# A change to a kernel

A Trainium2 kernel in raw Bass. Each change is traced through the code before it is run; then its result is given, and at the end why.

## The inputs

From the reference program:

~~~python
kernel_name = 'mk_lm_tower_d1_tok_ids768_r4_d7879d'
~~~

The reference program's inputs, by name, type and shape:

~~~text
x: int32 [8, 256]
L0_tok_emb_table: float32 [50257, 64]
L0_tok_spos0: float32 [3, 64]
L0_tok_spos1: float32 [3, 64]
L0_attn_gamma_in: float32 [192]
L0_attn_beta_in: float32 [192]
L0_attn_W_in: float32 [192, 768]
L0_attn_conv_w: float32 [384, 3]
L0_attn_conv_b: float32 [384]
L0_attn_x_proj_w: float32 [2, 384, 44]
L0_attn_dt_w: float32 [2, 12, 384]
L0_attn_dt_b: float32 [2, 384]
L0_attn_A_log: float32 [2, 384, 16]
L0_attn_D_skip: float32 [2, 384]
L0_attn_merge_w: float32 [2]
L0_attn_gamma_out: float32 [384]
L0_attn_beta_out: float32 [384]
L0_attn_W_out: float32 [384, 192]
L0_ffn_router_w: float32 [8, 192]
L0_ffn_probe_w: float32 [24, 192]
L0_ffn_router_emb: float32 [8, 24]
L0_ffn_fatigue: float32 [8]
L0_ffn_energy: float32 [8]
L0_ffn_w_fast1: float32 [8, 192, 768]
L0_ffn_w_slow1: float32 [8, 192, 768]
L0_ffn_h_fast1: float32 [8, 192, 768]
L0_ffn_m_gate1: float32 [8]
L0_ffn_b1: float32 [8, 768]
L0_ffn_w_fast2: float32 [8, 768, 192]
L0_ffn_w_slow2: float32 [8, 768, 192]
L0_ffn_h_fast2: float32 [8, 768, 192]
L0_ffn_m_gate2: float32 [8]
L0_ffn_b2: float32 [8, 192]
~~~

## The kernel

This version passes the check below. Parts that the changes do not touch are left out, as marked.

~~~python
import concourse.bass as bass
from concourse import mybir
from contextlib import ExitStack
FP32 = mybir.dt.float32
BF16 = mybir.dt.bfloat16
I32 = mybir.dt.int32
U32 = mybir.dt.uint32
ALU = mybir.AluOpType
ACT = mybir.ActivationFunctionType
AX = mybir.AxisListType
P = 128
BATCH, SEQ = 8, 256
TOK = BATCH * SEQ
TILES = TOK // P
SUB = 64
NPOS = 3
C = 192
KT, KC = 2, C // 2
DI = 384
DB = DI // P
NS = 16
RANK = 12
GT = 512
NG = TOK // GT
TG = GT // P
SG = GT // SEQ
# ... lines 27 to 32 stand in the diff
CH_CONV, CH_CB, CH_DTB, CH_ALOG, CH_D = 0, 3, 4, 6, 38
CH = 40
SHIFT = P.bit_length() - 1
# ... lines 36 to 42 stand in the diff
    def __init__(self, eng, sem, base=0):
        self.eng, self.sem, self.base, self.n = eng, sem, base, 0
# ... lines 45 to 47 left out
    def wait(self):
        self.eng.wait_ge(self.sem, self.base + self.n)
    def then(self, ins):
        self(ins)
        self.wait()
def build(nc, tok, emb, spos, pos, chan, w_in, gb_in, xproj, dt_w, gb_out, w_out, merge, w_route, emb_t,
          energy, fatigue, gates12, b1, b2, wf1, ws1, hf1, wf2, ws2, hf2, gates_dram, b_rows, x_rows, y_rows, out):
    ctx = ExitStack()
    with ctx:
        def sb(name, shape, dt=FP32):
            return ctx.enter_context(nc.sbuf_tensor(name, shape, dt))
        def sem(name):
            return ctx.enter_context(nc.semaphore(name))
        tok_sb = sb("tok_sb", [P, TILES], I32)
        ident = sb("ident", [P, P])
        pick = sb("pick", [96, 32], BF16)
        chan_sb = sb("chan_sb", [P, DB, CH])
        neg_a = sb("neg_a", [P, DB, 2, NS])
        d_merged = sb("d_merged", [P, DB])
        skip = sb("skip", [P, DB, P])
        gb_in_sb = sb("gb_in_sb", [KC, KT, 2])
        merge_sb = sb("merge_sb", [P, 2])
        w_route_sb = sb("w_route_sb", [KC, KT, RC])
        emb_t_sb = sb("emb_t_sb", [DR, E])
# ... lines 72 to 76 left out
        ones = sb("ones", [P, P])
        iota_e = sb("iota_e", [P, E])
        iota_i = sb("iota_i", [P, E], I32)
        iota_p = sb("iota_p", [P, P])
        iota_pi = sb("iota_pi", [P, P], I32)
        before = sb("before", [P, P])
        row_ii = sb("row_ii", [P, TOP, TILES], I32)
        row_lo_i = sb("row_lo_i", [P, TOP, TILES], I32)
        row_lo = sb("row_lo", [P, TOP, TILES])
        row_id = sb("row_id", [P, TOP, TILES])
        row_hi = sb("row_hi", [P, TOP, TILES])
        spare = sb("spare", [P, SLOTS])
        spare_i = sb("spare_i", [P, SLOTS], I32)
        ln_in = sb("ln_in", [P, TILES, C])
        ln_flat = ln_in[:].rearrange("p a b -> p (a b)")
        resid = sb("resid", [P, TILES, C])
        stats = sb("stats", [P, TILES, 6])
        mv = sb("mv", [P, TILES, 2])
        rs = sb("rs", [P, TILES])
        mv2 = sb("mv2", [P, TILES, 2])
        rs2 = sb("rs2", [P, TILES])
        nt1 = sb("nt1", [P, TILES])
        nt2 = sb("nt2", [P, TILES])
        gain = sb("gain", [P, E])
        gain_r = sb("gain_r", [P, E])
        gain_p = sb("gain_p", [P, E])
        gain_1 = sb("gain_1", [P, E])
        bias_e = sb("bias_e", [P, E])
        emb_sq = sb("emb_sq", [DR, E])
        ARENA = 41984
        arena = sb("arena", [P, ARENA])
        used = [0]
        def cut(shape, dt=FP32, parts=P):
            n = 1
            for s in shape:
                n *= s
            words = n if dt != BF16 else n // 2
            assert used[0] + words <= ARENA, used[0]
            v = arena[0:parts, used[0]:used[0] + words]
            used[0] += words
            if dt != FP32:
                v = v.bitcast(dt)
            if len(shape) == 2:
                v = v.rearrange("p (a b) -> p a b", b=shape[1])
            if len(shape) == 3:
                v = v.rearrange("p (a b c) -> p a b c", b=shape[1], c=shape[2])
            if len(shape) == 4:
                v = v.rearrange("p (a b c d) -> p a b c d", b=shape[1], c=shape[2], d=shape[3])
            return v
# ... lines 126 to 128 left out
        dt_all = [[cut([DB, GT]) for _ in range(2)] for _ in range(NG)]
        c_all = cut([NG, GT], BF16, parts=96)
        fronts = used[0]
        b_bc = [cut([QN, GT]) for _ in range(2)]
        decay = [[cut([QN, GT]) for _ in range(2)] for _ in range(2)]
        state = [cut([QN, GT]) for _ in range(DB)]
# ... lines 135 to 143 stand in the diff
        spos_sb = cut([2, NPOS, SUB])
        w_probe = cut([C], parts=DR)
# ... lines 146 to 150 left out
        rows = cut([TILES, SUB])
        sel_d = cut([TILES, 2, NPOS])
        sel_e = cut([TILES, 2, NPOS])
        sel_w = cut([TILES, 2, NPOS])
# ... lines 155 to 175 stand in the diff
        HOT_B, HOT_A = TOP * TILES * P // 2, TOP * TILES * SLOTS
# ... lines 177 to 180 left out
        w1 = cut([E, KT, H], parts=KC + 1)
# ... lines 182 to 188 left out
        w_out_sb = cut([DB, C])
# ... lines 190 to 197 left out
        LATE = E // 2
        used[0] = w1_at + LATE * KT * H
        gate_back = [cut([2, TG, DI]) for _ in range(2)]
        assert used[0] <= w2_at
        used[0] = w2_at + LATE * HB * C
        y_t = [cut([DB, GT]) for _ in range(2)]
        x_g = [cut([TG, C]) for _ in range(2)]
# ... lines 205 to 212 left out
        used[0] = tables
# ... lines 214 to 226 left out
        ps = ctx.enter_context(nc.psum_tensor("ps", [P, 8, 512], FP32))
        Y, BCAST = 0, 3
        y_ps = ps[:, Y:Y + DB, :].rearrange("p a b -> p (a b)")
# ... lines 230 to 236 stand in the diff
        a_step = sem("scalar_step")
        p_step = sem("pool_step")
        s_sel_d = sem("select_logits_ready")
        s_sel_e = sem("select_exp_ready")
        s_sel_w = sem("select_weights_ready")
        s_cp = sem("row_copied")
        s_mix1 = sem("second_mix_ready")
        s_ln = sem("variance_ready")
        s_rstd = sem("rstd_ready")
        s_lnin = sem("ln_in_ready")
        s_res = sem("resid_ready")
        s_nega = sem("decay_rate_exp_ready")
        s_xn = sem("xn_ready")
        s_xn_ps = sem("xn_transposed")
# ... lines 251 to 255 left out
        s_u = sem("u_ready")
        s_split = sem("bc_split_ready")
        s_dt_ps = sem("dt_product")
        s_pos = sem("softplus_pos_ready")
        s_e = sem("softplus_exp_ready")
        s_c = sem("softplus_corr_ready")
        s_rc = sem("softplus_pos_corrected")
        s_l = sem("softplus_log_ready")
# ... lines 264 to 266 left out
        s_gate_in = sem("gate_terms_ready")
        s_gate_st = [sem("gate_terms_stored_0"), sem("gate_terms_stored_1")]
        s_gate_ld = [sem("gate_terms_loaded_0"), sem("gate_terms_loaded_1")]
        s_b_st = [sem("b_rows_stored_0"), sem("b_rows_stored_1")]
        s_b_ld = [sem("b_forward_loaded"), sem("b_backward_loaded")]
        s_dt = sem("dt_ready")
        s_skip = sem("skip_diagonals_ready")
        s_w_out = sem("w_out_loaded")
# ... lines 275 to 278 left out
        s_rstd_y = sem("y_norm_rstd_ready")
        s_ln_y = sem("y_norm_variance_ready")
# ... lines 281 to 286 left out
        s_sum = sem("y_summed")
        s_yn = sem("y_normed")
# ... lines 289 to 291 left out
        s_xg = sem("x_g_ready")
# ... lines 293 to 295 left out
        s_r = sem("router_sums_kept")
        s_nrm = sem("norms_summed")
        s_nrm_r = sem("norms_rooted")
# ... lines 299 to 306 left out
        s_raw2 = sem("raw_second_weights_loaded")
        s_w1 = sem("first_weights_ready")
        s_w2 = sem("second_weights_ready")
        s_bias = sem("bias_row_loaded")
        s_xs = sem("expert_inputs_stored")
        s_hots = sem("hots_ready")
        s_cnt = sem("counts_product")
        s_place = sem("places_ready")
        s_held = sem("held_product")
# ... lines 316 to 332 left out
        s_esq = sem("embedding_squared")
        s_rset = sem("router_setup_product")
        s_wr = sem("router_weights_ready")
        s_store = sem("stored")
        s_passed = sem("waits_passed")
        FRONT_LOADS, PAR_LOADS = 2, 24
        DT_BANK = 2
        MUL0, SUM0 = DB, 2
# ... lines 341 to 344 left out
        def _(sp):
# ... lines 346 to 368 left out
            for g in range(NG):
                sp.wait_ge(s_lb, g + 1)
                for d in range(2):
                    sp.dma_start(b_rows[d, NS * g:NS * (g + 1), :], lb[g % 2][64 + NS * d:64 + NS * (d + 1), :]).then_inc(s_b_st[g % 2], 16)
            for i in range(2):
                sp.wait_ge(s_b_st[i], 32 * NG // 2)
            def load_b(G, d):
                sp.dma_start(b_bc[d].rearrange("p n t -> p (n t)"),
# ... lines 377 to 382 stand in the diff
                for d in range(2):
# ... lines 384 to 416 stand in the diff
                load_second(e)
            sp.wait_ge(s_o2, SLOTS)
            sp.wait_ge(s_scatter, 16 * SLOTS)
            for g in range(NG):
                sp.dma_start(y_back(g), y_rows[TOP * GT * g:TOP * GT * (g + 1), :].rearrange("(t p k) c -> p t (k c)", p=P, k=TOP)).then_inc(s_back[g], 16)
            for g in range(NG):
                sp.wait_ge(s_final, g + 1)
                sp.dma_start(out[GT * g:GT * (g + 1), :].rearrange("(t p) c -> p t c", p=P), resid[:, TG * g:TG * (g + 1), :]).then_inc(s_store, 16)
            sp.wait_ge(s_store, 16 * NG)
        @block.gpsimd
        def _(pool):
            g_ = nc.gpsimd
            st = Steps(pool, p_step)
# ... lines 430 to 436 stand in the diff
            g_.affine_select(out=ident[:], in_=ident[:], compare_op=ALU.not_equal, fill=1.0, base=0,
                             pattern=[[-1, P]], channel_multiplier=1).then_inc(s_ident, 1)
# ... lines 439 to 443 left out
            st(g_.iota(iota_pi[:], pattern=[[1, P]], base=0, channel_multiplier=0))
            st(g_.iota(row_ii[:], pattern=[[1, TOP], [TOP * P, TILES]], base=1, channel_multiplier=TOP))
            st(g_.iota(spare_i[:], pattern=[[P, SLOTS]], base=TOP * TOK + 1, channel_multiplier=1))
# ... lines 447 to 467 stand in the diff
                if g >= 2:
                    pool.wait_ge(s_gate_st[g % 2], 16)
                for i in range(2):
                    last = g_.tensor_tensor(gate_in[g % 2][:, i], sz[g % 2], gb_out_sb[:, i:i + 1, :].to_broadcast([P, TG, DI]), ALU.mult)
# ... lines 472 to 478 stand in the diff
                        d, blk = divmod(k, DB)
# ... lines 480 to 482 left out
                        pool.wait_ge(s_mul, PER_QUAD * G + k + 1)
                        g_.tensor_tensor(state[blk], dtu[d][:, blk:blk + 1, :].to_broadcast([P, QN, GT]),
                                         b_bc[d], ALU.mult).then_inc(s_in, 1)
            def combine(e):
                for raw, w, parts, row, loaded, made in ((raw1, w1, KC, 0, s_raw1, s_w1), (raw2, w2, P, 1, s_raw2, s_w2)):
                    f, s, h = (m.rearrange("p a b -> p (a b)") for m in raw)
                    n = w.shape[2] * w.shape[3]
                    flat = w.rearrange("p e a b -> p (e a b)")[0:parts]
                    pool.wait_ge(loaded, 48 * (e + 1))
                    st.then(g_.tensor_tensor(s, s, mg_sb[0:parts, row, e:e + 1].to_broadcast([parts, n]), ALU.mult))
                    st.then(g_.tensor_tensor(s, s, f, ALU.add))
                    g_.tensor_tensor(flat[:, n * e:n * (e + 1)], s, h, ALU.add).then_inc(made, 1)
            def gather(first, end):
                for s in range(first, end):
                    g_.indirect_dma_start(out=slot_rows[:, s, :], out_offset=None, in_=x_rows,
                                          in_offset=bass.IndirectOffsetOnAxis(ap=src_row[:, s:s + 1].bitcast(U32), axis=0)).then_inc(s_gather, 16)
            for e in range(LATE):
# ... lines 500 to 512 stand in the diff
                g_.indirect_dma_start(out=y_rows, out_offset=bass.IndirectOffsetOnAxis(ap=dst_row[:, s:s + 1].bitcast(U32), axis=0),
                                      in_=slot_rows[:, s, :], in_offset=None).then_inc(s_scatter, 16)
            pool.wait_ge(s_scatter, 16 * SLOTS)
        @block.vector
        def _(dve):
            v = nc.vector
            st = Steps(dve, v_step)
            v.memset(w_lb, 0.0)
# ... lines 521 to 549 stand in the diff
                st.wait()
                for t in range(n):
                    last = v.bn_aggr(m[:, t0 + t, :], stats[:, t0 + t, :])
                last.then_inc(done, 1)
            def newton(t0, n, m, root):
                var, r, a, b = m[:, t0:t0 + n, 1], root[:, t0:t0 + n], nt1[:, t0:t0 + n], nt2[:, t0:t0 + n]
                st.then(v.tensor_tensor(a, r, r, ALU.mult))
# ... lines 557 to 604 stand in the diff
                        dve.wait_ge(s_u, DB * (g - 2) + blk + 1)
                    cv = conv[g % 2][:, blk, :].rearrange("p (s t) -> p s t", t=SEQ)
                    bank = ps[:, 2 + blk, :]
                    xi = bank.rearrange("p (s t) -> p s t", t=SEQ)
                    st.then(v.tensor_scalar(conv[g % 2][:, blk, :], bank, chan_sb[:, blk, 1:2], chan_sb[:, blk, CH_CB:CH_CB + 1],
                                            ALU.mult, ALU.add))
                    st.then(v.scalar_tensor_tensor(cv[:, :, 1:SEQ], xi[:, :, 0:SEQ - 1], chan_sb[:, blk, 0:1],
# ... lines 612 to 619 stand in the diff
                st(v.tensor_copy(c_all[0:32, g, :], bank[0:32, :]))
                st.then(v.tensor_copy(c_hi, bank))
                st.then(v.tensor_tensor(c_rest, bank, c_hi, ALU.subtract))
                st(v.tensor_copy(c_all[32:64, g, :], c_rest[32:64, :]))
# ... lines 624 to 655 stand in the diff
            st.wait()
            dve.sem_inc(s_mul, MUL0)
            dve.sem_inc(s_scan, PER_QUAD)
# ... lines 659 to 687 left out
            for g in range(NG):
                if g + 1 < NG:
                    with dve.Fori(NQ * g, NQ * g + NQ - 1) as G:
                        quad(G)
                    quad(NQ * g + NQ - 1, following=g + 1)
                else:
# ... lines 694 to 704 stand in the diff
                    i = TG * g + t
                    st(v.scalar_tensor_tensor(y_all[g][:, t, :], y_all[g][:, t, :], mv[:, i, 0:1], gate_back[g % 2][:, 0, t, :],
                                              ALU.subtract, ALU.mult))
                st.wait()
                for t in range(TG):
                    i = TG * g + t
                    last = v.scalar_tensor_tensor(y_all[g][:, t, :], y_all[g][:, t, :], rs[:, i:i + 1], gate_back[g % 2][:, 1, t, :],
                                                  ALU.mult, ALU.add)
                last.then_inc(s_yn, 1)
            def add_layer(g):
                dve.wait_ge(s_o_ps, g + 1)
                part = resid[:, TG * g:TG * (g + 1), :]
                v.tensor_tensor(part.rearrange("p (a b) c -> p a (b c)", b=2), part.rearrange("p (a b) c -> p a (b c)", b=2),
                                ps[:, 3:5, 0:2 * C], ALU.add).then_inc(s_added, 1)
                dve.wait_ge(s_added, g + 1)
                moments(lambda t: resid[:, TG * g + t, :], TG * g, TG, mv2, s_ln2)
            def norm_x(g):
                dve.wait_ge(s_rstd2, g + 1)
                newton(TG * g, TG, mv2, rs2)
                if g >= 2:
                    dve.wait_ge(s_xg_ps, g - 1)
                    dve.wait_ge(s_xs, 16 * (g - 1))
                for t in range(TG):
# ... lines 728 to 738 stand in the diff
            dve.wait_ge(s_nrm, 1)
            st(v.tensor_reduce(rt_1["n2"][:], rt_sq, AX.X, ALU.add))
            st.wait()
            dve.sem_inc(s_nrm_r, 1)
            dve.wait_ge(s_nrm_r, 3)
            st(v.tensor_scalar(rt_1["m"][:], rt_1["n"][:], 1e-12, None, ALU.max))
            st(v.tensor_scalar(gain_r[:], gain[:], 1e-12, None, ALU.max))
            st.wait()
# ... lines 747 to 850 left out
            for g in range(NG):
# ... lines 852 to 854 left out
                for k in range(TOP):
# ... lines 856 to 861 left out
                    if k == 0:
                        st.wait()
                last.then_inc(s_final, 1)
        @block.scalar
# ... lines 866 to 882 stand in the diff
                act.wait_ge(s_xn_ps, g + 1)
                if g >= 2:
                    act.wait_ge(s_z, TG * (g - 1))
# ... lines 886 to 894 stand in the diff
                    a.activation(u_all[g][:, blk, :], conv[g % 2][:, blk, :], ACT.Silu).then_inc(s_u, 1)
                if g >= 2:
                    act.wait_ge(s_gate_in, g - 1)
                for t in range(TG):
                    n = TG * g + t
                    act.wait_ge(s_z, n + 1)
                    a.activation(sz[g % 2][:, t, :], ps[:, 5 + n % 3, 0:DI], ACT.Silu).then_inc(s_sz, 1)
            def keep_lb(g):
                act.wait_ge(s_lb_ps, g + 1)
                if g >= 2:
                    act.wait_ge(s_b_st[g % 2], 32)
                a.activation(lb[g % 2], ps[0:96, 0, :], ACT.Copy).then_inc(s_lb, 1)
            a.preload_act_table_set("natural_log_exp_and_others")
            keep_lb(0)
# ... lines 909 to 928 stand in the diff
                out_b = decay[d][blk % 2].rearrange("p n (s t) -> p n s t", t=SEQ)
                src = dt_all[g][d][:, blk, :].rearrange("p (s t) -> p s t", t=SEQ)
                lo, hi = (1, SEQ) if d == 0 else (0, SEQ - 1)
                for n in range(QN):
                    q = G - NQ * g
                    scale = neg_a[:, blk, d, bass.ds(q * QN + n, 1)]
                    last = a.activation(out_b[:, n, :, lo:hi], src[:, :, lo:hi], ACT.Exp, scale=scale)
                last.then_inc(s_decay, 1)
            def keep_y(g):
                act.wait_ge(s_sum, SUM0 + NQ * PER_QUAD * (g + 1))
                a.activation(y_all[g].rearrange("p t d -> p (t d)"), y_ps, ACT.Copy).then_inc(s_yv, 1)
            act.wait_ge(s_dt, 2 * NG)
            for g in range(NG):
# ... lines 942 to 944 left out
                        keep_y(g - 1)
# ... lines 946 to 963 stand in the diff
                    a.activation(x_g_t[(g - 1) % 2], ps[0:KC, 5:5 + KT, :], ACT.Copy).then_inc(s_xg_t, 1)
# ... lines 965 to 975 stand in the diff
                act.wait_ge(s_gt_ps, part + 1)
                a.activation(gate_t[:, GT * part:GT * (part + 1)], ps[0:E, 3 + part, :], ACT.Copy).then_inc(s_gt, 1)
            def copy_x(s, half):
# ... lines 979 to 981 left out
                a.activation(x_cur[half], slot_rows[:, bass.ds(s, 1), :].rearrange("p a c -> p (a c)"), ACT.Copy).then_inc(s_xc, 1)
# ... lines 983 to 1008 left out
        def _(pe):
            t_ = nc.tensor
            mm = t_.matmul
            def transpose(o, src, parts, start=True):
# ... lines 1013 to 1024 stand in the diff
                    for k in range(KT):
                        last = transpose(ps[0:KC, k, P * t:P * t + P], xn[g % 2][:, t, KC * k:KC * k + KC], P)
                last.then_inc(s_xn_ps, 1)
# ... lines 1028 to 1077 left out
            def add(k, G, opens=False):
                blk = k % DB
                pe.wait_ge(s_mul, PER_QUAD * G + k + 1 + MUL0)
                for n in range(QN):
                    for t in range(TG):
                        c = t * DB + blk
                        first = opens and n == 0 and (t == 0 or c // 4 != (c - DB) // 4)
# ... lines 1085 to 1104 left out
                add(4, G)
            pe.wait_ge(s_lb, NG)
# ... lines 1107 to 1112 stand in the diff
                with pe.Fori(NQ * g + 1, NQ * g + NQ - 1) as G:
                    quad(g, G)
                quad(g, NQ * g + NQ - 1, tiles=(2, 3))
# ... lines 1116 to 1121 stand in the diff
                    if g:
# ... lines 1123 to 1277 left out
    gates_dram = nc.dram_tensor("gates_dram", (NG, P, GATE_W), FP32, kind="Internal").ap()
    b_rows = nc.dram_tensor("b_rows", (2, NG * NS, GT), FP32, kind="Internal").ap()
    x_rows = nc.dram_tensor("x_rows", (TOK, C), FP32, kind="Internal").ap()
    y_rows = nc.dram_tensor("y_rows", (TOP * TOK + SLOTS * P, C), FP32, kind="Internal").ap()
    build(nc, gates_dram=gates_dram, b_rows=b_rows, x_rows=x_rows, y_rows=y_rows, out=out, **aps)
    r = run_bass_kernel_spmd(nc, [arrays], core_ids=[0])
    return r.results[0]["out"].reshape(BATCH, SEQ, C)
~~~

## The check

Each version is built for the chip and then run in the instruction-level simulator with its race detector on. The run must end, and the outputs must be finite and agree with the reference within bounds. A version can fail by a data race, a semaphore race, a deadlock, NaN or inf, wrong values, a read of memory that it has not written, or a refusal by the build. The simulator fills memory that was never written with NaN and refuses most reads of bytes that still belong to an earlier tile.

## Change 1, to the kernel above

~~~diff
--- before.py
+++ after.py
@@ -27,6 +27,8 @@
 NQ, QN = 4, 4
 E, H = 8, 768
 HB = H // P
+HT = TILES // 2
+SP = 3
 DR = 24
 RC = E + DR + 1 + E
 EPS = 1e-5
@@ -36,7 +38,7 @@
 PER_QUAD = 2 * DB
 TOP = 2
 SLOTS = (TOP * TOK - E) // P + E
-SLOTS_BATCH = 8
+BATCHES = (0, 2, 8, 16, 24, 32, SLOTS)
 HH = H // 2
 GATE_W = 2 * TG * DI
 class Steps:
@@ -135,9 +137,9 @@
         prod = [cut([QN, GT]) for _ in range(2)]
         dtu = [ln_flat[:, DB * GT * d:DB * GT * (d + 1)].rearrange("p (b t) -> p b t", b=DB) for d in range(2)]
         used[0] = temps
+        conv = [cut([DB, GT]) for _ in range(2)]
+        sz = [cut([TG, DI]) for _ in range(2)]
         gate_in = [cut([2, TG, DI]) for _ in range(2)]
-        sz = [cut([TG, DI]) for _ in range(2)]
-        conv = [cut([DB, GT]) for _ in range(2)]
         used[0] = fronts
         w_in_sb = cut([KT, 2 * DI], parts=KC)
         pos_sb = cut([2, C])
@@ -155,21 +157,16 @@
         sel_m = cut([TILES, 2])
         sel_s = cut([TILES, 2])
         sel_r = cut([TILES, 2])
-        mix = [cut([TILES, SUB]) for _ in range(2)]
+        mix = [cut([HT, SUB]) for _ in range(2)]
         used[0] = after_params
-        sp_abs = [cut([DB, GT]) for _ in range(2)]
-        sp_pos = [cut([DB, GT]) for _ in range(2)]
-        sp_e = [cut([DB, GT]) for _ in range(2)]
-        sp_w = [cut([DB, GT]) for _ in range(2)]
-        sp_l = sp_abs
         lb = [cut([GT], parts=96) for _ in range(2)]
-        xn_at = used[0]
-        xn = [cut([TG, C]) for _ in range(2)]
-        xn_t = [cut([KT, GT], parts=KC) for _ in range(2)]
-        used[0] = xn_at
         c_rest = cut([GT], parts=96)
         c_hi = cut([GT], BF16, parts=96)
         c_mid = cut([GT], BF16, parts=96)
+        sp_pos, sp_e, sp_w = zip(*[[cut([DB, GT]) for _ in range(3)] for _ in range(SP)])
+        used[0] -= 3 * DB * GT
+        xn = [cut([TG, C]) for _ in range(2)]
+        xn_t = [cut([KT, GT], parts=KC) for _ in range(2)]
         used[0] = 0
         slot_rows = cut([SLOTS, C])
         slot_flat = slot_rows.rearrange("p a b -> p (a b)")
@@ -230,7 +227,9 @@
         s_tok = sem("tokens_loaded")
         s_front = sem("front_loaded")
         s_par = sem("params_loaded")
-        s_rows = sem("rows_gathered")
+        s_rows = [sem("rows_gathered_0"), sem("rows_gathered_1")]
+        s_ln_in = sem("layer_norm_variance_ready")
+        s_rstd_in = sem("layer_norm_rstd_ready")
         s_ident = sem("ident_ready")
         s_setup_v = sem("setup_vector")
         v_step = sem("vector_step")
@@ -377,6 +376,7 @@
                              b_rows[d, bass.ds(QN * G, QN), :].rearrange("(o n) t -> o (n t)", o=1).to_broadcast([P, QN * GT])).then_inc(s_b_ld[d], 16)
             sp.wait_ge(s_dt_ps, NG * 2 * DB)
             sp.wait_ge(s_dt, 2 * NG)
+            sp.wait_ge(s_rset, 1)
             load_b(0, 0)
             load_b(0, 1)
             with sp.Fori(1, NG * NQ) as G:
@@ -384,33 +384,16 @@
                     sp.wait_ge(s_in, PER_QUAD * G + DB * d - DB)
                     load_b(G, d)
             sp.wait_ge(s_sum, SUM0 + NG * NQ * PER_QUAD)
-            sp.dma_start(w_out_sb, w_out).then_inc(s_w_out, 16)
-            def load_gate(g):
-                sp.dma_start(gate_back[g % 2].rearrange("p a b c -> p (a b c)"), gates_dram[g]).then_inc(s_gate_ld[g % 2], 16)
             def load_first(e):
                 for k, src in enumerate((wf1, ws1, hf1)):
                     sp.dma_start(raw1[k], src[bass.ds(e, 1), :, :, :].rearrange("e p a b -> (e p) a b")).then_inc(s_raw1, 16)
             def load_second(e):
                 for k, src in enumerate((wf2, ws2, hf2)):
                     sp.dma_start(raw2[k], src[bass.ds(e, 1), :, :, :].rearrange("e p a b -> (e p) a b")).then_inc(s_raw2, 16)
-            load_gate(0)
-            load_gate(1)
+            sp.dma_start(w1[KC:KC + 1, 0:LATE, 1, :], b1[:, 0:LATE, :]).then_inc(s_bias, 16)
             load_first(0)
             load_second(0)
-            sp.dma_start(w1[KC:KC + 1, 0:LATE, 1, :], b1[:, 0:LATE, :]).then_inc(s_bias, 16)
-            for g in range(NG):
-                sp.wait_ge(s_xg, g + 1)
-                sp.dma_start(x_rows[GT * g:GT * (g + 1), :].rearrange("(t p) c -> p t c", p=P), x_g[g % 2]).then_inc(s_xs, 16)
-                if g + 2 < NG:
-                    load_gate(g + 2)
-                if g == 1:
-                    sp.wait_ge(s_w1, 1)
-                    load_first(1)
-                    sp.wait_ge(s_w2, 1)
-                    load_second(1)
-            sp.wait_ge(s_r, NG)
-            sp.dma_start(w1[KC:KC + 1, LATE:E, 1, :], b1[:, LATE:E, :]).then_inc(s_bias, 16)
-            with sp.Fori(2, E) as e:
+            with sp.Fori(1, E) as e:
                 sp.wait_ge(s_w1, e)
                 load_first(e)
                 sp.wait_ge(s_w2, e)
@@ -430,7 +413,7 @@
             pool.wait_ge(s_tok, 16)
             for t in range(TILES):
                 g_.indirect_dma_start(out=rows[:, t, :], out_offset=None, in_=emb,
-                                      in_offset=bass.IndirectOffsetOnAxis(ap=tok_sb[:, t:t + 1].bitcast(U32), axis=0)).then_inc(s_rows, 16)
+                                      in_offset=bass.IndirectOffsetOnAxis(ap=tok_sb[:, t:t + 1].bitcast(U32), axis=0)).then_inc(s_rows[t // HT], 16)
             st(g_.memset(ident[:], 0.0))
             st(g_.memset(pick[:], 0.0))
             st.wait()
@@ -447,21 +430,24 @@
             st.wait()
             g_.affine_select(out=before[:], in_=before[:], compare_op=ALU.is_ge, fill=0.0, base=-1,
                              pattern=[[1, P]], channel_multiplier=-1).then_inc(s_ident, 1)
-            pool.wait_ge(s_sel_w, 1)
+            pool.wait_ge(s_sel_w, 2)
             pool.wait_ge(s_front, 16 * FRONT_LOADS)
-            dst = ln_in[:, :, 2 * SUB:3 * SUB]
+            half = slice(HT, TILES)
+            dst = ln_in[:, half, 2 * SUB:3 * SUB]
             for k in range(NPOS):
                 o = dst if k == 0 else mix[1]
-                st.then(g_.tensor_tensor(o, spos_sb[:, 1:2, k, :].to_broadcast([P, TILES, SUB]),
-                                         sel_w[:, :, 1, k:k + 1].to_broadcast([P, TILES, SUB]), ALU.mult))
+                st.then(g_.tensor_tensor(o, spos_sb[:, 1:2, k, :].to_broadcast([P, HT, SUB]),
+                                         sel_w[:, half, 1, k:k + 1].to_broadcast([P, HT, SUB]), ALU.mult))
                 if k:
                     ins = g_.tensor_tensor(dst, dst, mix[1], ALU.add)
                     if k == NPOS - 1:
                         ins.then_inc(s_mix1, 1)
                     else:
                         st.then(ins)
-            pool.wait_ge(s_lnin, 1)
-            g_.tensor_tensor(resid[:], resid[:], ln_in[:], ALU.add).then_inc(s_res, 1)
+            for h in range(2):
+                half = slice(HT * h, HT * (h + 1))
+                pool.wait_ge(s_lnin, h + 1)
+                g_.tensor_tensor(resid[:, half, :], resid[:, half, :], ln_in[:, half, :], ALU.add).then_inc(s_res, 1)
             pool.wait_ge(s_par, 16 * PAR_LOADS)
             for g in range(NG):
                 pool.wait_ge(s_sz, TG * (g + 1))
@@ -472,7 +458,7 @@
                 last.then_inc(s_gate_in, 1)
             for n in range(2 * NG):
                 pool.wait_ge(s_c, n + 1)
-                g_.tensor_tensor(sp_pos[n % 2], sp_pos[n % 2], sp_w[n % 2], ALU.subtract).then_inc(s_rc, 1)
+                g_.tensor_tensor(sp_pos[n % SP], sp_pos[n % SP], sp_w[n % SP], ALU.subtract).then_inc(s_rc, 1)
             for g in range(NG):
                 with pool.Fori(NQ * g, NQ * (g + 1)) as G:
                     for k in range(PER_QUAD):
@@ -500,13 +486,12 @@
                 combine(e)
             pool.wait_ge(s_src, 1)
             pool.wait_ge(s_xs, 16 * NG)
-            for b, first in enumerate(range(0, SLOTS, SLOTS_BATCH)):
-                end = min(first + SLOTS_BATCH, SLOTS)
+            for b, (first, end) in enumerate(zip(BATCHES, BATCHES[1:])):
                 gather(first, end)
                 pool.wait_ge(s_gather, 16 * end)
                 pool.sem_inc(s_slot_in, end - first)
-                if LATE + b < E:
-                    combine(LATE + b)
+                if b >= 1 and LATE + b - 1 < E:
+                    combine(LATE + b - 1)
             pool.wait_ge(s_dst, 1)
             for s in range(SLOTS):
                 pool.wait_ge(s_y, s + 1)
@@ -521,29 +506,6 @@
             v.memset(w_route_sb[:, :, E + DR:E + DR + 1], 1.0)
             v.memset(eps_sb[:], EPS)
             v.memset(ones[:], 1.0).then_inc(s_setup_v, 1)
-            dve.wait_ge(s_rows, 16 * TILES)
-            six = rows[:, :, 0:2 * NPOS].rearrange("p t (i k) -> p t i k", k=NPOS)
-            st.then(v.tensor_reduce(sel_m, six, AX.X, ALU.max))
-            v.tensor_tensor(sel_d, six, sel_m.unsqueeze(3).to_broadcast([P, TILES, 2, NPOS]), ALU.subtract).then_inc(s_sel_d, 1)
-            dve.wait_ge(s_sel_e, 1)
-            st.then(v.tensor_reduce(sel_s, sel_e, AX.X, ALU.add))
-            st.then(v.reciprocal(sel_r, sel_s))
-            v.tensor_tensor(sel_w, sel_e, sel_r.unsqueeze(3).to_broadcast([P, TILES, 2, NPOS]), ALU.mult).then_inc(s_sel_w, 1)
-            dve.wait_ge(s_sel_w, 1)
-            dve.wait_ge(s_front, 16 * FRONT_LOADS)
-            dst = ln_in[:, :, SUB:2 * SUB]
-            for k in range(NPOS):
-                o = dst if k == 0 else mix[0]
-                st.then(v.tensor_tensor(o, spos_sb[:, 0:1, k, :].to_broadcast([P, TILES, SUB]),
-                                        sel_w[:, :, 0, k:k + 1].to_broadcast([P, TILES, SUB]), ALU.mult))
-                if k:
-                    st.then(v.tensor_tensor(dst, dst, mix[0], ALU.add))
-            dve.wait_ge(s_cp, 1)
-            dve.wait_ge(s_mix1, 1)
-            st.then(v.scalar_tensor_tensor(
-                resid[:].rearrange("p (b t) c -> p b (t c)", t=2), ln_in[:].rearrange("p (b t) c -> p b (t c)", t=2),
-                float(C) ** 0.5, pos_sb.rearrange("p t c -> p (t c)").unsqueeze(1).to_broadcast([P, BATCH, 2 * C]),
-                ALU.mult, ALU.add))
             def moments(src, t0, n, m, done):
                 for t in range(n):
                     st(v.bn_stats(stats[:, t0 + t, :], src(t)))
@@ -557,48 +519,84 @@
                 st.then(v.scalar_tensor_tensor(b, var, EPS, a, ALU.add, ALU.mult))
                 st.then(v.tensor_scalar(a, b, -0.5, 1.5, ALU.mult, ALU.add))
                 st.then(v.tensor_tensor(r, r, a, ALU.mult))
-            moments(lambda t: resid[:, t, :], 0, TILES, mv, s_ln)
-            dve.wait_ge(s_rstd, 1)
-            newton(0, TILES, mv, rs)
-            for t in range(TILES):
-                last = v.tensor_scalar(ln_in[:, t, :], resid[:, t, :], mv[:, t, 0:1], rs[:, t:t + 1], ALU.subtract, ALU.mult)
-            last.then_inc(s_lnin, 1)
-            dve.wait_ge(s_lnin, 1)
-            moments(lambda t: ln_in[:, t, :], 0, TILES, mv, s_ln)
-            dve.wait_ge(s_rstd, 2)
-            newton(0, TILES, mv, rs)
-            dve.wait_ge(s_par, 16 * (PAR_LOADS))
-            dve.wait_ge(s_nega, 1)
-            st(v.tensor_scalar(neg_a[:], neg_a[:], -1.0, None, ALU.mult))
-            st.then(v.tensor_scalar(d_merged[:], chan_sb[:, :, CH_D], merge_sb[:, 0:1], None, ALU.mult))
-            st(v.scalar_tensor_tensor(d_merged[:], chan_sb[:, :, CH_D + 1], merge_sb[:, 1:2], d_merged[:], ALU.mult, ALU.add))
-            dve.wait_ge(s_res, 1)
-            st.wait()
-            v.tensor_tensor(emb_sq[:], emb_t_sb[:], emb_t_sb[:], ALU.mult).then_inc(s_esq, 1)
-            dve.wait_ge(s_rset, 1)
-            st(v.tensor_copy(gain_1[:], ps[:, 7, 0:E]))
-            v.tensor_copy(w_route_sb[:, :, E + DR + 1:RC], ps[0:KC, 5:5 + KT, 0:E]).then_inc(s_wr, 1)
-            dve.wait_ge(s_ident, 2)
-            st(v.tensor_copy(iota_e[:], iota_i[:]))
-            st(v.tensor_copy(iota_p[:], iota_pi[:]))
-            st(v.tensor_copy(row_id[:], row_ii[:]))
-            st(v.tensor_copy(spare[:], spare_i[:]))
-            st.then(v.tensor_scalar(row_lo_i[:], row_ii[:], 63, None, ALU.bitwise_and))
-            st.then(v.tensor_copy(row_lo[:], row_lo_i[:]))
-            st(v.tensor_tensor(row_hi[:], row_id[:], row_lo[:], ALU.subtract))
-            for blk in range(DB):
-                last = v.tensor_scalar(skip[:, blk, :], ident[:], d_merged[:, blk:blk + 1], None, ALU.mult)
-            last.then_inc(s_skip, 1)
+            def select(h):
+                half = slice(HT * h, HT * (h + 1))
+                dve.wait_ge(s_rows[h], 16 * HT)
+                six = rows[:, half, 0:2 * NPOS].rearrange("p t (i k) -> p t i k", k=NPOS)
+                st.then(v.tensor_reduce(sel_m[:, half], six, AX.X, ALU.max))
+                v.tensor_tensor(sel_d[:, half], six, sel_m[:, half].unsqueeze(3).to_broadcast([P, HT, 2, NPOS]), ALU.subtract).then_inc(s_sel_d, 1)
+                dve.wait_ge(s_sel_e, h + 1)
+                st.then(v.tensor_reduce(sel_s[:, half], sel_e[:, half], AX.X, ALU.add))
+                st.then(v.reciprocal(sel_r[:, half], sel_s[:, half]))
+                v.tensor_tensor(sel_w[:, half], sel_e[:, half], sel_r[:, half].unsqueeze(3).to_broadcast([P, HT, 2, NPOS]), ALU.mult).then_inc(s_sel_w, 1)
+                dve.wait_ge(s_sel_w, h + 1)
+                dve.wait_ge(s_front, 16 * FRONT_LOADS)
+            def mix_in(h, i):
+                half = slice(HT * h, HT * (h + 1))
+                dst = ln_in[:, half, SUB * (i + 1):SUB * (i + 2)]
+                for k in range(NPOS):
+                    o = dst if k == 0 else mix[0]
+                    st.then(v.tensor_tensor(o, spos_sb[:, i:i + 1, k, :].to_broadcast([P, HT, SUB]),
+                                            sel_w[:, half, i, k:k + 1].to_broadcast([P, HT, SUB]), ALU.mult))
+                    if k:
+                        st.then(v.tensor_tensor(dst, dst, mix[0], ALU.add))
+            def embed(h):
+                half = slice(HT * h, HT * (h + 1))
+                dve.wait_ge(s_cp, h + 1)
+                st.then(v.scalar_tensor_tensor(
+                    resid[:, half, :].rearrange("p (b t) c -> p b (t c)", t=2), ln_in[:, half, :].rearrange("p (b t) c -> p b (t c)", t=2),
+                    float(C) ** 0.5, pos_sb.rearrange("p t c -> p (t c)").unsqueeze(1).to_broadcast([P, BATCH // 2, 2 * C]),
+                    ALU.mult, ALU.add))
+                moments(lambda t: resid[:, HT * h + t, :], HT * h, HT, mv, s_ln)
+            def norm_twice(h):
+                half = slice(HT * h, HT * (h + 1))
+                dve.wait_ge(s_rstd, h + 1)
+                newton(HT * h, HT, mv, rs)
+                st.then(v.tensor_tensor(nt1[:, half], rs[:, half], rs[:, half], ALU.mult))
+                v.tensor_tensor(mv2[:, half, 1], mv[:, half, 1], nt1[:, half], ALU.mult).then_inc(s_ln_in, 1)
+                for t in range(HT * h, HT * (h + 1)):
+                    last = v.tensor_scalar(ln_in[:, t, :], resid[:, t, :], mv[:, t, 0:1], rs[:, t:t + 1], ALU.subtract, ALU.mult)
+                last.then_inc(s_lnin, 1)
+                dve.wait_ge(s_lnin, h + 1)
+                dve.wait_ge(s_rstd_in, h + 1)
+                newton(HT * h, HT, mv2, rs2)
             def norm_in(g):
                 if g >= 2:
                     dve.wait_ge(s_xn_ps, g - 1)
                 for t in range(TG):
                     i = g * TG + t
-                    last = v.tensor_scalar(xn[g % 2][:, t, :], ln_in[:, i, :], mv[:, i, 0:1], rs[:, i:i + 1], ALU.subtract, ALU.mult)
+                    last = v.tensor_scalar(xn[g % 2][:, t, :], ln_in[:, i, :], rs2[:, i:i + 1], None, ALU.mult)
                 last.then_inc(s_xn, 1)
+            def constants():
+                dve.wait_ge(s_nega, 1)
+                st(v.tensor_scalar(neg_a[:], neg_a[:], -1.0, None, ALU.mult))
+                st.then(v.tensor_scalar(d_merged[:], chan_sb[:, :, CH_D], merge_sb[:, 0:1], None, ALU.mult))
+                st(v.scalar_tensor_tensor(d_merged[:], chan_sb[:, :, CH_D + 1], merge_sb[:, 1:2], d_merged[:], ALU.mult, ALU.add))
+                v.tensor_tensor(emb_sq[:], emb_t_sb[:], emb_t_sb[:], ALU.mult).then_inc(s_esq, 1)
+                dve.wait_ge(s_ident, 2)
+                st(v.tensor_copy(iota_e[:], iota_i[:]))
+                st(v.tensor_copy(iota_p[:], iota_pi[:]))
+                st(v.tensor_copy(row_id[:], row_ii[:]))
+                st(v.tensor_copy(spare[:], spare_i[:]))
+                st.then(v.tensor_scalar(row_lo_i[:], row_ii[:], 63, None, ALU.bitwise_and))
+                st.then(v.tensor_copy(row_lo[:], row_lo_i[:]))
+                st(v.tensor_tensor(row_hi[:], row_id[:], row_lo[:], ALU.subtract))
+                for blk in range(DB):
+                    last = v.tensor_scalar(skip[:, blk, :], ident[:], d_merged[:, blk:blk + 1], None, ALU.mult)
+                last.then_inc(s_skip, 1)
+            select(0)
+            mix_in(0, 0)
+            mix_in(0, 1)
+            embed(0)
+            norm_twice(0)
             norm_in(0)
             norm_in(1)
-            for g in range(NG):
+            select(1)
+            mix_in(1, 0)
+            dve.wait_ge(s_mix1, 1)
+            embed(1)
+            dve.wait_ge(s_par, 16 * PAR_LOADS)
+            def convolve(g):
                 for blk in range(DB):
                     dve.wait_ge(s_xi, DB * g + blk + 1)
                     if g >= 2:
@@ -612,8 +610,14 @@
                                                    cv[:, :, 1:SEQ], ALU.mult, ALU.add))
                     v.scalar_tensor_tensor(cv[:, :, 0:SEQ - 1], xi[:, :, 1:SEQ], chan_sb[:, blk, 2:3],
                                            cv[:, :, 0:SEQ - 1], ALU.mult, ALU.add).then_inc(s_conv, 1)
-                if g + 2 < NG:
-                    norm_in(g + 2)
+            convolve(0)
+            norm_twice(1)
+            norm_in(2)
+            convolve(1)
+            norm_in(3)
+            constants()
+            convolve(2)
+            convolve(3)
             def split_c(g):
                 dve.wait_ge(s_cc_ps, g + 1)
                 bank = ps[0:96, 1, :]
@@ -624,32 +628,37 @@
                 st.then(v.tensor_copy(c_mid[64:96, :], c_rest[64:96, :]))
                 v.tensor_tensor(c_all[64:96, g, :], c_rest[64:96, :], c_mid[64:96, :], ALU.subtract).then_inc(s_split, 1)
             def correction(n):
+                w, e = sp_w[n % SP], sp_e[n % SP]
                 dve.wait_ge(s_e, n + 1)
-                st.then(v.tensor_scalar(sp_w[n % 2], sp_e[n % 2], 1.0, None, ALU.add))
-                v.scalar_tensor_tensor(sp_w[n % 2], sp_w[n % 2], -1.0, sp_e[n % 2], ALU.add, ALU.subtract).then_inc(s_c, 1)
+                st.then(v.tensor_scalar(w, e, 1.0, None, ALU.add))
+                v.scalar_tensor_tensor(w, w, -1.0, e, ALU.add, ALU.subtract).then_inc(s_c, 1)
             def dt_sum(n):
+                dt = dt_all[n // 2][n % 2]
                 dve.wait_ge(s_l, n + 1)
                 dve.wait_ge(s_rc, n + 1)
-                v.tensor_tensor(dt_all[n // 2][n % 2], sp_pos[n % 2], sp_l[n % 2], ALU.add).then_inc(s_dt, 1)
-            dve.wait_ge(s_xn_ps, NG)
-            dve.wait_ge(s_u, NG * DB)
+                v.tensor_tensor(dt, sp_pos[n % SP], dt, ALU.add).then_inc(s_dt, 1)
             for n in range(2 * NG):
                 if n % 2 == 0:
                     if n:
                         dve.wait_ge(s_split, n // 2)
                     split_c(n // 2)
                 correction(n)
-                if n == 1:
-                    for i in range(2):
-                        dve.wait_ge(s_gate_st[i], 16 * NG // 2)
                 if n:
                     dt_sum(n - 1)
             dt_sum(2 * NG - 1)
             def times_u(g, d):
                 v.scalar_tensor_tensor(dtu[d], dt_all[g][d], merge_sb[:, d:d + 1], u_all[g], ALU.mult, ALU.mult).then_inc(s_x, 1)
+            dve.wait_ge(s_rset, 1)
+            st(v.tensor_copy(gain_1[:], ps[:, 7, 0:E]))
+            st.wait()
+            v.tensor_copy(w_route_sb[:, :, E + DR + 1:RC], ps[0:KC, 7, E:(1 + KT) * E].rearrange("p (k e) -> p k e", k=KT)).then_inc(s_wr, 1)
+            dve.wait_ge(s_res, 2)
+            dve.wait_ge(s_xn_ps, NG)
             dve.wait_ge(s_dt, 2 * NG)
             times_u(0, 0)
             times_u(0, 1)
+            for i in range(2):
+                dve.wait_ge(s_b_st[i], 32 * NG // 2)
             for d in range(2):
                 for b in range(2):
                     st(v.memset(decay[d][b].rearrange("p n (s t) -> p n s t", t=SEQ)[:, :, :, 0 if d == 0 else SEQ - 1], 0.0))
@@ -694,11 +703,9 @@
                     with dve.Fori(NQ * g, NQ * (g + 1)) as G:
                         quad(G)
             alone(dve)
-            for g in range(NG):
+            def moments_y(g):
                 dve.wait_ge(s_yv, g + 1)
                 moments(lambda t: y_all[g][:, t, :], TG * g, TG, mv, s_ln_y)
-            dve.wait_ge(s_rstd_y, 1)
-            newton(0, TILES, mv, rs)
             def gate_y(g):
                 dve.wait_ge(s_gate_ld[g % 2], 16 * (g // 2 + 1))
                 for t in range(TG):
@@ -728,11 +735,17 @@
                     i = TG * g + t
                     last = v.tensor_scalar(x_g[g % 2][:, t, :], resid[:, i, :], mv2[:, i, 0:1], rs2[:, i:i + 1], ALU.subtract, ALU.mult)
                 last.then_inc(s_xg, 1)
-            gate_y(0)
-            for g in range(NG):
-                add_layer(g)
+            for h in range(2):
+                moments_y(2 * h)
+                moments_y(2 * h + 1)
+                dve.wait_ge(s_rstd_y, h + 1)
+                newton(HT * h, HT, mv, rs)
+                if h == 0:
+                    gate_y(0)
+            for g in range(NG):
                 if g + 1 < NG:
                     gate_y(g + 1)
+                add_layer(g)
                 norm_x(g)
             dve.wait_ge(s_xs, 16 * NG)
             dve.wait_ge(s_r, NG)
@@ -866,17 +879,22 @@
         def _(act):
             a = nc.scalar
             a.preload_act_table_set("natural_log_exp_and_others")
-            act.wait_ge(s_sel_d, 1)
-            a.activation(sel_e, sel_d, ACT.Exp).then_inc(s_sel_e, 1)
-            a.activation(ln_in[:, :, 0:SUB], rows, ACT.Copy).then_inc(s_cp, 1)
             st = Steps(act, a_step)
             def rstd(t0, n, m, root, ready, k, done):
                 act.wait_ge(ready, k)
                 st.then(a.activation(nt2[:, t0:t0 + n], m[:, t0:t0 + n, 1], ACT.Ln, bias=eps_sb[:]))
                 a.activation(root[:, t0:t0 + n], nt2[:, t0:t0 + n], ACT.Exp, scale=-0.5).then_inc(done, 1)
             act.wait_ge(s_setup_v, 1)
-            rstd(0, TILES, mv, rs, s_ln, 1, s_rstd)
-            rstd(0, TILES, mv, rs, s_ln, 2, s_rstd)
+            def select_exp(h):
+                half = slice(HT * h, HT * (h + 1))
+                act.wait_ge(s_sel_d, h + 1)
+                a.activation(sel_e[:, half], sel_d[:, half], ACT.Exp).then_inc(s_sel_e, 1)
+                a.activation(ln_in[:, half, 0:SUB], rows[:, half], ACT.Copy).then_inc(s_cp, 1)
+            def norm_roots(h):
+                rstd(HT * h, HT, mv, rs, s_ln, h + 1, s_rstd)
+                rstd(HT * h, HT, mv2, rs2, s_ln_in, h + 1, s_rstd_in)
+            select_exp(0)
+            norm_roots(0)
             act.wait_ge(s_par, 16 * (PAR_LOADS))
             a.activation(neg_a[:], chan_sb[:, :, CH_ALOG:CH_ALOG + 2 * NS].rearrange("p b (d n) -> p b d n", n=NS), ACT.Exp).then_inc(s_nega, 1)
             def keep_xn_t(g):
@@ -886,9 +904,12 @@
                 for k in range(KT):
                     a.activation(xn_t[g % 2][:, k, :], ps[0:KC, k, :], ACT.Identity, scale=gb_in_sb[:, k, 0:1],
                                  bias=gb_in_sb[:, k, 1:2]).then_inc(s_xn_t, 1)
+            select_exp(1)
             keep_xn_t(0)
-            for g in range(NG):
-                if g + 1 < NG:
+            keep_xn_t(1)
+            norm_roots(1)
+            for g in range(NG):
+                if 0 < g < NG - 1:
                     keep_xn_t(g + 1)
                 for blk in range(DB):
                     act.wait_ge(s_conv, DB * g + blk + 1)
@@ -909,20 +930,28 @@
             for g in range(NG):
                 for d in range(2):
                     n = 2 * g + d
-                    if g:
-                        act.wait_ge(s_dt, n - 1)
+                    if n >= SP:
+                        act.wait_ge(s_dt, n - SP + 1)
+                    if n == 0:
+                        act.wait_ge(s_u, NG * DB)
+                    if n == 2:
+                        act.wait_ge(s_gate_in, NG)
+                    if n == 4:
+                        for i in range(2):
+                            act.wait_ge(s_gate_st[i], 16 * NG // 2)
+                    dt = dt_all[g][d]
                     for blk in range(DB):
                         act.wait_ge(s_dt_ps, DB * n + blk + 1)
                         bias = chan_sb[:, blk, CH_DTB + d:CH_DTB + d + 1]
                         bank = ps[:, DT_BANK + DB * d + blk, :]
-                        st(a.activation(sp_abs[d][:, blk, :], bank, ACT.Abs, bias=bias))
-                        a.activation(sp_pos[d][:, blk, :], bank, ACT.Relu, bias=bias).then_inc(s_pos, 1)
+                        st(a.activation(dt[:, blk, :], bank, ACT.Abs, bias=bias))
+                        a.activation(sp_pos[n % SP][:, blk, :], bank, ACT.Relu, bias=bias).then_inc(s_pos, 1)
                     st.wait()
-                    a.activation(sp_e[d], sp_abs[d], ACT.Exp, scale=-1.0).then_inc(s_e, 1)
+                    a.activation(sp_e[n % SP], dt, ACT.Exp, scale=-1.0).then_inc(s_e, 1)
                     if d == 1 and g + 1 < NG:
                         keep_lb(g + 1)
                     act.wait_ge(s_e, n + 1)
-                    a.activation(sp_l[d], sp_e[d], ACT.Ln, bias=1.0).then_inc(s_l, 1)
+                    a.activation(dt, sp_e[n % SP], ACT.Ln, bias=1.0).then_inc(s_l, 1)
             def exps(k, g, G):
                 d, blk = divmod(k, DB)
                 act.wait_ge(s_scan, PER_QUAD * G + k + PER_QUAD + (-3, -5, -1)[blk])
@@ -946,18 +975,32 @@
                 with act.Fori(NQ * g + 1, NQ * (g + 1)) as G:
                     for k in range(PER_QUAD):
                         exps(k, g, G)
+            def load_gate(g):
+                act.dma_start(gate_back[g % 2].rearrange("p a b c -> p (a b c)"), gates_dram[g]).then_inc(s_gate_ld[g % 2], 16)
+            act.wait_ge(s_sum, SUM0 + NG * NQ * PER_QUAD)
+            act.dma_start(w_out_sb, w_out).then_inc(s_w_out, 16)
+            load_gate(0)
+            load_gate(1)
             keep_y(NG - 1)
-            act.wait_ge(s_ln_y, NG)
-            rstd(0, TILES, mv, rs, s_ln_y, NG, s_rstd_y)
+            for h in range(2):
+                rstd(HT * h, HT, mv, rs, s_ln_y, NG // 2 * (h + 1), s_rstd_y)
             for g in range(NG + 1):
                 if g:
                     rstd(TG * (g - 1), TG, mv2, rs2, s_ln2, g, s_rstd2)
+                if g == NG:
+                    act.wait_ge(s_wr, 1)
+                    a.activation(gain[:], gain_1[:], ACT.Sqrt).then_inc(s_nrm_r, 1)
                 if g < NG:
                     act.wait_ge(s_yt_ps, g + 1)
                     if g >= 2:
                         act.wait_ge(s_o_ps, g - 1)
                     a.activation(y_t[g % 2], ps[:, 0:DB, :], ACT.Copy).then_inc(s_yt, 1)
+                    if g + 2 < NG:
+                        act.wait_ge(s_yn, g + 1)
+                        load_gate(g + 2)
                 if g:
+                    act.wait_ge(s_xg, g)
+                    act.dma_start(x_rows[GT * (g - 1):GT * g, :].rearrange("(t p) c -> p t c", p=P), x_g[(g - 1) % 2]).then_inc(s_xs, 16)
                     act.wait_ge(s_xg_ps, g)
                     if g >= 3:
                         act.wait_ge(s_r_ps, g - 2)
@@ -965,11 +1008,11 @@
                     act.wait_ge(s_r_ps, g)
                     a.activation(routed[:, TG * (g - 1):TG * g, :],
                                  ps[:, 7, :].rearrange("p (t c) -> p t c", t=TG)[:, :, 0:RC], ACT.Copy).then_inc(s_r, 1)
+            act.dma_start(w1[KC:KC + 1, LATE:E, 1, :], b1[:, LATE:E, :]).then_inc(s_bias, 16)
             act.wait_ge(s_r, NG)
             a.activation(rt_sq, routed[:, :, E:E + DR], ACT.Square).then_inc(s_nrm, 1)
-            act.wait_ge(s_nrm_r, 1)
+            act.wait_ge(s_nrm_r, 2)
             a.activation(rt_1["n"][:], rt_1["n2"][:], ACT.Sqrt).then_inc(s_nrm_r, 1)
-            a.activation(gain[:], gain_1[:], ACT.Sqrt).then_inc(s_nrm_r, 1)
             act.wait_ge(s_gd, 1)
             a.activation(rt_1["e"][:], rt_1["d"][:], ACT.Exp).then_inc(s_ge, 1)
             for part in range(4):
@@ -1013,12 +1056,6 @@
                 return mm(o, src, ident[0:parts, 0:parts], start=start, stop=True, is_transpose=True, skip_group_check=True)
             pe.wait_ge(s_ident, 1)
             pe.wait_ge(s_par, 16 * (PAR_LOADS))
-            pe.wait_ge(s_esq, 1)
-            mm(ps[:, 7, 0:E], ones[0:DR, :], emb_sq[:], start=True, stop=True)
-            for k in range(KT):
-                last = mm(ps[0:KC, 5 + k, 0:E], w_probe[:, KC * k:KC * k + KC], emb_t_sb[:], start=True, stop=True)
-            last.then_inc(s_rset, 1)
-            pe.wait_ge(s_wr, 1)
             def norm_transposes(g):
                 pe.wait_ge(s_xn, g + 1)
                 for t in range(TG):
@@ -1107,6 +1144,11 @@
             pe.wait_ge(s_split, NG)
             pe.wait_ge(s_pos, 2 * NG * DB)
             pe.wait_ge(s_skip, 1)
+            pe.wait_ge(s_esq, 1)
+            mm(ps[:, 7, 0:E], ones[0:DR, :], emb_sq[:], start=True, stop=True)
+            for k in range(KT):
+                last = mm(ps[0:KC, 7, (1 + k) * E:(2 + k) * E], w_probe[:, KC * k:KC * k + KC], emb_t_sb[:], start=True, stop=True)
+            last.then_inc(s_rset, 1)
             pe.sem_inc(s_sum, SUM0)
             for g in range(NG):
                 quad(g, NQ * g, first=True, tiles=(0, 1))
@@ -1116,6 +1158,7 @@
             add(PER_QUAD - 1, NG * NQ - 1)
             pe.wait_ge(s_yv, NG)
             pe.wait_ge(s_w_out, 16)
+            pe.wait_ge(s_wr, 1)
             for g in range(NG + 1):
                 if g < NG:
                     pe.wait_ge(s_yn, g + 1)
~~~

### Trace

1. Hunks in order.
- Constants: `HT` = 8, `SP` = 3, `BATCHES` replaces `SLOTS_BATCH`.
- Arena: `conv`, `sz`, `gate_in` reordered from `temps`; `mix` halved; `sp_abs` and `sp_l` dropped; `lb`, `c_*`, three `sp_*` sets; `xn`, `xn_t` over the third set.
- Semaphores: `s_rows` becomes a pair; `s_ln_in`, `s_rstd_in` are new.
- SP: waits `s_rset` before `load_b`; gate, `w_out`, `x_rows` and late-bias DMAs leave; weight loop from 1.
- Pool: half 1 second mix only, residual add by halves, `n % SP`, new gather batches.
- Vector: halves, analytic second norm, new order, in-place `dt`, `gain_1` and `w_route_sb` moved, `s_b_st` wait, y norm by halves, `gate_y(g + 1)` before `add_layer(g)`.
- Scalar: halves, `dt` scratch, four kinds of DMA, early `gain`.
- PE: router setup moves after the front and into bank 7.

2. Arena under `after_params`, in words. Old mixing data: `rows` 1024, `sel_d/e/w` 288, `sel_m/s/r` 96, `mix` 1024, ending at 2432. New: `lb` 0..1024, `c_*` 1024..2048, three sets of 4608 from 2048 to 15872. `xn` starts at 2048 + 9216 = 11264 and with `xn_t` takes 1536 + 2048 = 3584 of the third set. Does `norm_in(0)` hit half 1's `rows` or `mix`? No, 11264 is above 2432. The old end was 12288 + 1024 + 3584 = 16896, so space shrinks.

3. Third set over `xn`/`xn_t`. Scalar first writes `sp_pos[2]` at n=2, after `act.wait_ge(s_gate_in, NG)`. That count needs every gate product, so every `s_sz`, so every z matmul; `s_u` at 12 covers the xi matmuls. The readers of `xn` and `xn_t` are finished.

4. `dt` as scratch. `dt_all` is 8 × 1536 = 12288 words, and `conv` 3072 + `sz` 3072 + `gate_in` 6144 is also 12288. The definition of `temps` is left out; the waits match `temps` being the start of `dt_all`. Then `dt(0,*)` lies on `conv`, `dt(1,*)` on `sz`, `dt(2,*)` and `dt(3,*)` on `gate_in`. Scalar waits `s_u` 12 at n=0, `s_gate_in` 4 at n=2, and both `s_gate_st` at 32 at n=4; each store semaphore gets two 16s. Each first write follows the last reader.

5. Three-deep softplus. At n=3 scalar waits `s_dt` >= 1, so `dt_sum(0)` has used set 0, after `correction(0)` and pool's subtraction. At n=7 it waits 5, i.e. `dt_sum(4)`, same set 1. Vector reaches `dt_sum(n-3)` in trip n-2, which needs nothing that scalar raises later than `s_e` n-1, so no cycle. Within one n: Abs into `dt`, `st.wait()`, Exp, wait `s_e`, Ln into `dt`, then `s_l` before the vector add. Closed.

6. Half 0 front. Eight gathers give `s_rows[0]` 128 = `16 * HT`. `mix_in(0,0)` and `(0,1)` write columns 64..192, the copy writes 0..64 and raises `s_cp`; `embed(0)` waits it. Half 1 takes columns 128..192 from pool, which waits `s_sel_w` 2, and vector waits `s_mix1` before `embed(1)`. Eight tiles as 4 × 2 match `BATCH // 2`. All bytes have a writer.

7. Second norm: `mv2[..,1]` = var·rs², and `norm_in` multiplies by `rs2` without a mean. The first normalisation leaves mean zero to rounding, and `newton` refines `rs2` with the same EPS. `nt2` is rewritten by scalar only after `s_ln_in`, which follows the first Newton. Values agree within rounding.

8. Deadlock in the front? Scalar runs `keep_xn_t(0)`, `keep_xn_t(1)`, `norm_roots(1)`, then Silu. `norm_roots(1)` needs `s_ln_in` 2, after `convolve(0)`, which needs xi 1..3. Could PE put all four z tiles before xi? The z banks are `5 + n % 3`, so the fourth z needs a `s_sz`, yet the earlier scalar order also took the three convolutions before any `s_sz`; such a PE order would have hung there. PE's lines here are left out but unchanged. `norm_in(2)` precedes `convolve(2)` and `norm_in(3)` precedes `convolve(3)`, as `keep_xn_t(2)` and `(3)` need. No cycle.

9. Router setup in bank 7. Dt banks run 2 + 3d + blk, up to 7; PE waits `s_pos` 24, and the Abs reads precede each Relu. The three matmuls use columns 0..8, 8..16, 16..24, each a lone `start=True, stop=True`. The Trainium skill's PSUM page says `first_mm` clears bits and not data, so they keep each other's results. Does the scan write bank 7 while vector reads? Broadcast lines are left out; `BCAST` 3 with `QN` 4 suggests banks 3..6, not proved. `w_probe` lies under `b_bc` (2304..2496 past `fronts`), and SP's new `s_rset` wait closes that.

10. Scan start. `lb` may now lie under `decay`; the new vector waits `s_b_st` >= 64 match two groups × 32 per semaphore, and PE's reads of `lb` precede `s_dt` 8. `dtu` lies on `ln_in`: `s_res` 2 covers pool's reads.

11. y tail. `s_ln_y` reaches 2 and 4, matching `NG // 2 * (h + 1)`. `load_gate(2)` is issued after `s_yn` 1 and `load_gate(3)` after `s_yn` 2; vector asks for 32 on the matching semaphore at `gate_y(2)` and `(3)`. No increments mix.

12. `gate_y(g + 1)` now precedes `add_layer(g)`. Can PE's output product for g+1 overwrite banks 3..4 before the add reads them? That product needs `y_t` of g+1, which scalar writes only after `rstd(... s_ln2, g + 1 ...)`, and `s_ln2` follows `add_layer(g)`. Closed by that wait. `x_g[0]` for g=2 is guarded by `s_xs` 16 as before.

13. Late bias and experts. The late `b1` DMA overlays `gate_back`, but scalar has by then waited `s_xg` 4, after the last `gate_y`. `s_bias` now rises from two queues; its waiter is left out, and a wait for 32 is unambiguous. `s_nrm_r` >= 2 needs both the vector increment and the `gain` one; vector still waits 3. `gain_1` is ordered by `s_wr`.

14. `SLOTS` = 4088 // 128 + 8 = 39. `BATCHES` gives six batches, 2+6+8+8+8+7 = 39; `combine` runs for b=1..4, experts 4..7. SP's e=1..7 loads wait `s_w1` e and `s_w2` e; raw buffers are free then.

15. The riskiest new access is scalar's Abs write into `dt_all` over `conv`, `sz` and `gate_in`; the waits at n=0, 2 and 4 close it, given the layout inferred from matching sizes. The residual doubts are bank 7 during the scan and the waiter of `s_bias`, both in unprinted lines. No printed line leads to a failure, so a pass is forecast.

Verdict before the run: it passes the check (chance of passing: 80 in 100).

### Result

The version failed with a semaphore race.

~~~text
SemaphoreRace: DVE (I-1845) waits for semaphore $188 expert_inputs_stored >= 16, which can be met by Activation (I-3272) (incremented it to 16) and also by Activation (I-3285) (incremented it to 32): on hardware the wait may pass after either.
~~~

## Trying a fix

The 16 is the threshold of `dve.wait_ge(s_xs, 16 * (g - 1))` in `norm_x(2)`. Activation I-3272 and I-3285 are the `x_rows` DMAs of groups 0 and 1, whose increments bring `s_xs` to 16 and 32. The change moved them to scalar, where group 1's DMA waits only for `s_xg` 2, raised by `norm_x(1)` before the vector wait. It is thus ordered neither after that wait nor after group 0's completion, and sharing a queue does not supply this. Its partial increments may fill the count while `x_g[0]` is still being read. The wait for 32 has the same slip with group 2. A repair must order each store after its predecessor's completion; a wait at the moved DMA cures both and leaves every total, including 64, unchanged.

~~~diff
--- before.py
+++ after.py
@@ -1001,4 +1001,6 @@
                 if g:
                     act.wait_ge(s_xg, g)
+                    if g >= 2:
+                        act.wait_ge(s_xs, 16 * (g - 1))
                     act.dma_start(x_rows[GT * (g - 1):GT * g, :].rearrange("(t p) c -> p t c", p=P), x_g[(g - 1) % 2]).then_inc(s_xs, 16)
                     act.wait_ge(s_xg_ps, g)
~~~

Scalar now waits 16, 32 and 48 before the second, third and fourth stores, so every increment beyond a vector threshold follows the increments counted there. The new waits are unambiguous because the next store has not been issued. The awaited DMA already has its inputs, so no cycle arises, and no space or total changes. The remaining risk is a hidden second fault, chiefly around the unprinted `s_bias` waiter or bank 7. Chance of passing: 82 in 100.

The patched version passed the check.

The run confirms that ordering the stores cures the race and that the forecast's doubts over `s_bias` and bank 7 hid no fault under the check; the patched version was not run on a chip. The patch adds more order than needed: no two stores overlap, and the wait for 48 serves no printed vector wait, since the next threshold is 64. The waits for 16 and 32 were not tested alone. The try's "must" is also too strict: a later store may instead be ordered after the vector wait that does not count it.

## Why change 1 failed

An increment that a wait does not count, but that can help to fill the count in place of one that it does, is safe only when it is ordered after that wait or after the increments that it counts. The skill's DMA page gives the reason: engines finish independently, so two in-flight DMAs on one semaphore can fill the count together.

Before the change SP issued store 0 and then `load_gate(2)`, and vector ran `gate_y(2)`, which waits for that load, before `norm_x(1)` allowed store 1; likely the checker took that as order. The failing version has no such link between the stores, and by the page a chip that runs it is exposed too.

The trace in hindsight. Step 12 is false: "`x_g[0]` for g=2 is guarded by `s_xs` 16 as before." It assumed that an unchanged wait kept its protection when its DMAs moved to the scalar queue. Step 1 had listed the move. Step 15's "No printed line leads to a failure" falls with it, since the wait, the stores and their guards are all printed.

The printed scalar loop shows the loss. In trip 0 `load_gate(2)` is issued, in trip 1 `load_gate(3)` and then store 0, in trip 2 store 1. Both gate loads now precede store 0, so no later wait on `s_gate_ld` says anything about it.

Step 11 made the needed check for `s_gate_ld`: vector waits for load 0 before `s_yn` 1 allows load 2. The same test on `s_xs` fails in the failing version. Step 13's doubt over `s_bias` was no fault under the check: the patched version keeps those DMAs.

To carry over. When DMAs that share a semaphore move to another queue or change places with other loads, check for every wait below the total that the next DMA is issued only after that wait, or after the DMAs that it counts are known complete, and look for an unrelated load that used to prove it.
